# A change to a kernel

A Trainium2 kernel in raw Bass. Each change is traced through the code before it is run; then its result is given, and at the end why.

## The inputs

The reference program's inputs, by name, type and shape:

~~~text
x: float32 [4, 512, 512]
ctx_2048: float32 [4, 64, 512]
mask_BxSxS2_ff0: float32 [4, 512, 64]
g_xattn: float32 [2]
g_ffn: float32 [2]
L0_xattn_wq: float32 [512, 2048]
L0_xattn_wk: float32 [512, 512]
L0_xattn_wv: float32 [512, 512]
L0_xattn_wo: float32 [2048, 512]
L0_xattn_wk_ctx: float32 [512, 512]
L0_xattn_wv_ctx: float32 [512, 512]
L0_xattn_q_norm_w: float32 [128]
L0_xattn_k_norm_w: float32 [128]
L0_ffn_gate_w: float32 [16, 512]
L0_ffn_w_gate: float32 [16, 512, 352]
L0_ffn_w_up: float32 [16, 512, 352]
L0_ffn_w_down: float32 [16, 352, 512]
L0_ffn_sw_gate: float32 [512, 704]
L0_ffn_sw_up: float32 [512, 704]
L0_ffn_sw_down: float32 [704, 512]
L1_xattn_wq: float32 [512, 512]
L1_xattn_bq: float32 [512]
L1_xattn_wk: float32 [512, 512]
L1_xattn_bk: float32 [512]
L1_xattn_wv: float32 [512, 512]
L1_xattn_bv: float32 [512]
L1_xattn_wo: float32 [512, 512]
L1_xattn_bo: float32 [512]
L1_ffn_w1: float32 [2048, 512]
L1_ffn_g1: float32 [512]
L1_ffn_w2: float32 [2048, 512]
L1_ffn_g2: float32 [512]
L1_ffn_w3: float32 [512, 2048]
L1_ffn_g3: float32 [2048]
~~~

## The kernel

This version passes the check below. Parts that the changes do not touch are left out, as marked.

~~~python
from contextlib import ExitStack
import numpy as np
import concourse.bass as bass
from concourse import mybir
F32 = mybir.dt.float32
F32R = mybir.dt.float32r
BF16 = mybir.dt.bfloat16
F16 = mybir.dt.float16
I32 = mybir.dt.int32
ALU = mybir.AluOpType
ACT = mybir.ActivationFunctionType
AX = mybir.AxisListType
P = 128
B = 4
L = 512
D = 512
KD = D // P
NT = B * L // P
BT = L // P
T = 64
HD = 128
KVH = 4
GH = 4
KEYS = T + L
E = 16
TOPK = 4
I = 352
IS = 704
# ... lines 29 to 40 left out
class Chain:
    def __init__(self, eng, sem):
        self.eng, self.sem, self.before, self.count = eng, sem, 0, 0
    def base(self, before):
        self.before, self.count = before, 0
# ... lines 46 to 48 left out
    def order(self):
        self.eng.wait_ge(self.sem, self.before + self.count)
class Scope:
# ... lines 52 to 57 left out
    def sb(self, name, shape, dt=F32):
        return self.ctx.enter_context(self.nc.sbuf_tensor(f"{self.stage}_{name}", shape, dt))
    def ps(self, name, shape, dt=F32):
        return self.ctx.enter_context(self.nc.psum_tensor(f"{self.stage}_{name}", shape, dt))
    def sem(self, name):
        self.sems.append(self.nc.alloc_semaphore(f"{self.stage}_{name}"))
        return self.sems[-1]
def hold(eng):
    eng.nop(nofuse=True)
def mm3(pe, out, lhs_hi, lhs_lo, rhs_hi, rhs_lo, first, last):
    pe.matmul(out, lhs_hi, rhs_lo, start=first, stop=False)
    pe.matmul(out, lhs_lo, rhs_hi, start=False, stop=False)
    return pe.matmul(out, lhs_hi, rhs_hi, start=False, stop=last)
def attention0_stage(nc, x, ident, tri, gates, xT, xh, xl, next_weights, next_loaded, xn_dram, x_in, ctx_in, wq_in, wk_in, wv_in, wo_in, wkc_in, wvc_in, qw_in, kw_in, g_xattn, g_ffn,
                     consts, kctx_dram, vctx_dram, ffn_in, tern_dram, total_dram, mean):
    PE_ORDER = {"last": "W0 W1 W2 W3 R0 P0 P1 V0 R1 P2 V1 P3 V2 R2 P4 V3 R3 V4", -3: "Z0 Z1 R0 R1 R2 R3 C0 C1",
                -2: "k0 k1 q0 q1 H0 q2 q3 H1",
                -1: "k0 k1 G0 K T R q0 q1 q2 q3",
                "first": "S0 S1 k0 k1 G1 S2 R q0 S3 q1 K T q2 q3",
                0: "S0 W0 W1 S1 W2 W3 P0 k0 k1 S2 R P1 V0 q0 P2 V1 S3 P3 K V2 q1 T P4 V3 q2 V4 q3",
                1: "S0 W0 W1 S1 W2 W3 P0 k0 k1 S2 R P1 V0 S3 K q0 T V1 q1 q2 q3",
                2: "S0 W0 W1 S1 W2 W3 P0 k0 k1 S2 R P1 V0 q0 S3 P2 V1 K q1 T V2 q2 q3",
                3: "S0 W0 W1 S1 W2 W3 P0 k0 k1 S2 R P1 V0 q0 P2 V1 S3 P3 K V2 q1 T V3 q2 q3"}
# ... lines 81 to 94 stand in the diff
    BEGIN, END = -3, SLOTS + 2
# ... lines 96 to 101 stand in the diff
    AHEAD = {"S": 0, "W": -2, "k": 2, "P": -1, "V": -1, "K": 1, "T": 1, "q": 2, "R": 5}
    def steps(order, s):
        kind = s if s < 0 else "first" if s == 0 else "last" if s == SLOTS else s % BT
# ... lines 105 to 113 left out
    def bank_order(firsts):
        taken = []
        for s in range(BEGIN, END):
            for name, i in steps(PE_ORDER, s):
# ... lines 118 to 124 left out
                elif live(s, AHEAD[name]):
                    taken.append((name, s + AHEAD[name], i))
        return {use: (n % 2, taken[n - 2] if n > 1 else None) for n, use in enumerate(taken)}
    A_USE = bank_order("WkVqCG")
    TR_USE = bank_order("PKTZRH")
# ... lines 130 to 146 left out
    def tile(t):
        return t + 1
    def opened(t):
        return t + 2
    def batch(t):
        return t // BT + 1
    def head(h):
        return lambda t: GH * t + h + 1
    def turn(kt):
        return lambda t: 14 * (t // BT) + (0, 2, 5, 9)[t % BT] + kt + 1
# ... lines 157 to 160 left out
    def until(eng, sem, count, t, m):
        if m is not None:
            assert count(t) > 0
            eng.wait_ge(sem, count(t) + (count(t + PERIOD) - count(t)) * m)
        elif count(t) > 0:
            eng.wait_ge(sem, count(t))
    def keys(t):
        return T + P * (t % BT + 1)
    def par(t):
        return t // BT % 2
    with ExitStack() as ctx:
        s_ = Scope(nc, ctx, "a0")
# ... lines 173 to 175 left out
        wkvh = s_.sb("wkvh", [P, KD, 2 * HD], F32R)
        wkvl = s_.sb("wkvl", [P, KD, 2 * HD], F32R)
        cw = {n: s_.sb(f"cos_{n}", [P, BT, HD]) for n in "qk"}
        sw = {n: s_.sb(f"sin_{n}", [P, BT, 2, HD // 2]) for n in "qk"}
        kw = s_.sb("kw", [P, HD])
        causal = s_.sb("causal", [P, P], BF16)
# ... lines 182 to 199 stand in the diff
        ssc, msc, src = (s_.sb(n, [P, 2, KVH]) for n in ("ssc", "msc", "src"))
        nmax, rs, rec = (s_.sb(n, [P, 2, GH]) for n in ("nmax", "rs", "rec"))
        pw = s_.sb("pw", [P, 2, 512])
# ... lines 203 to 207 left out
        wrow = sq[:].rearrange("p h d -> p (h d)")[:, 0:2 * HD].rearrange("p (j d) -> p j d", j=2)
        ctx_raw = qa[:].rearrange("p u h d -> p (u h d)")[:, 0:2 * D].rearrange("p (t d) -> p t d", t=2)
        wkv = pw[:].rearrange("p u n -> p (u n)").rearrange("p (k a n) -> p k a n", k=KD, a=2)
        even, odd = (pr[u][:].rearrange("p h n -> p (h n)") for u in range(2))
# ... lines 212 to 224 stand in the diff
        TR = s_.ps("TR", [P, 2, 512])
        A = s_.ps("A", [P, 2, 512])
        ctx_loaded, tab_loaded, raw_loaded = s_.sem("ctx_loaded"), s_.sem("tab_loaded"), s_.sem("raw_loaded")
# ... lines 228 to 231 left out
        late_ready = s_.sem("late_ready")
        ident_loaded, causal_loaded, gates_loaded, tri_loaded = (s_.sem(n) for n in ("ident_loaded", "causal_loaded", "gates_loaded", "tri_loaded"))
        x_loaded = [s_.sem(f"x_loaded{b}") for b in range(B)]
        x_stats, x_var, x_rstd, xn_ready, xn_turned, xT_ready, gates_ready = (s_.sem(n) for n in (
            "x_stats", "x_var", "x_rstd", "xn_ready", "xn_turned", "xT_ready", "gates_ready"))
        whi_ready, wlo_ready, xhi_ready, xlo_ready = (s_.sem(n) for n in ("whi_ready", "wlo_ready", "xhi_ready", "xlo_ready"))
        s_full, o_full, wo_full, q_full, kv_full, ck_full, cv_full = (s_.sem(n) for n in (
            "s_full", "o_full", "wo_full", "q_full", "kv_full", "ck_full", "cv_full"))
# ... lines 240 to 245 stand in the diff
        ck_sq, ck_sum, ck_done, ck_ms, ck_rs, ck_ready, ck_copied, cv_copied = (s_.sem(n) for n in (
            "ck_sq", "ck_sum", "ck_done", "ck_ms", "ck_rs", "ck_ready", "ck_copied", "cv_copied"))
        ck_stored, cv_stored, ck_loaded, cv_loaded = (s_.sem(n) for n in ("ck_stored", "cv_stored", "ck_loaded", "cv_loaded"))
# ... lines 249 to 256 left out
        SPLIT = KEYS // 2
# ... lines 258 to 261 left out
            return slice(t % PERIOD * P, (t % PERIOD + 1) * P)
        def key_cols(t):
# ... lines 264 to 269 stand in the diff
                def load_pair(g, dst, first_in, second_in, sem):
                    for a, src in enumerate((first_in, second_in)):
                        sp.dma_start(dst[:, :, a], src[:, bass.ds(g * HD, HD)].rearrange("(k p) n -> p k n", p=P)).then_inc(sem, 16)
                def load_q(g):
                    sp.dma_start(raw[:], wq_in[:, bass.ds(g * GH * HD, GH * HD)].rearrange("(k p) n -> p k n", p=P)).then_inc(raw_loaded, 16)
                def load_o(g):
                    sp.dma_start(raw[:], wo_in[bass.ds(g * GH * HD, GH * HD), :].rearrange("(k p) n -> p k n", p=P)).then_inc(raw_loaded, 16)
# ... lines 277 to 283 left out
                    sp.dma_start(tern_piece(n // FFN_PIECES, n % FFN_PIECES), tern[:, n % 2]).then_inc(tern_stored[n % 2], 16)
                def load_x(b):
# ... lines 286 to 295 stand in the diff
                def store_values(c):
                    sp.wait_ge(cv_copied, c + 1)
                    sp.dma_start(vctx_dram[c * P:(c + 1) * P], vc[:, c]).then_inc(cv_stored, 16)
# ... lines 299 to 308 left out
                sp.dma_start(causal_in, consts["causal"]).then_inc(causal_loaded, 16)
                for k in range(KD):
                    sp.dma_start(wvc[k], wvc_in[k * P:(k + 1) * P]).then_inc(wvc_loaded, 16)
                sp.dma_start(graw[:, :, 0], g_xattn.partition_broadcast(P), allow_slow_non_contiguous=True).then_inc(gates_loaded, 16)
                sp.dma_start(graw[:, :, 1], g_ffn.partition_broadcast(P), allow_slow_non_contiguous=True).then_inc(gates_loaded, 16)
                for b in range(1, B):
# ... lines 315 to 322 left out
                load_piece(0)
                load_piece(1)
# ... lines 325 to 330 stand in the diff
                sp.wait_ge(cv_stored, 32)
                for s in range(SLOTS):
# ... lines 333 to 340 stand in the diff
                        if s % PERIOD == 3:
                            sp.wait_ge(wlo_ready, 8 * g)
# ... lines 343 to 363 left out
                    if s == NEXT_WEIGHTS_SLOT:
                        sp.wait_ge(xlo_ready, s + 4)
                        for j, (src, pieces) in enumerate(zip(next_weights, ([(0, IS)], [(IS // P * P, IS), (0, IS // P * P)]))):
                            for k in range(KD):
                                at = L + j * IS
                                for lo, hi in pieces:
                                    sp.dma_start(xT[:, k, at:at + hi - lo], src[k * P:(k + 1) * P, lo:hi]).then_inc(next_loaded[j][k], 16)
# ... lines 371 to 388 left out
            def _(act):
                act.wait_ge(ident_loaded, 16)
                act.activation(ident_b[:], ident[:], ACT.Copy).then_inc(half_ready, 1)
                def do(name, i, s, m):
                    if name == "z":
                        act.wait_ge(ctx_turned, i + 1)
                        act.activation(ctxT[i], TR[:, TR_USE["Z", i, 0][0]].rearrange("p (k t) -> p k t", k=KD),
                                       ACT.Copy).then_inc(ctx_copied, 1)
                    if name == "r" and s < SLOTS and row(s, 5, i) is not None:
                        t = row(s, 5, i)
                        act.wait_ge(xn_turned, t + 1)
                        act.activation(xT[:, :, tok(t)], TR[:, TR_USE["R", t, 0][0]].rearrange("p (k t) -> p k t", k=KD),
                                       ACT.Copy).then_inc(xT_ready, 1)
                    if name == "u" and (s == BEGIN or s % PERIOD == PERIOD - 3):
                        t = 0 if s == BEGIN else s + 3
                        if live(t, 0):
                            act.wait_ge(wkv_loaded, 32 * (t // PERIOD + 1))
                            until(act, kv_full, tile, t - 1, m)
                            act.activation(wkvh[:], wkv.rearrange("p k a n -> p k (a n)"), ACT.Copy).then_inc(kvh_ready, 1)
                    if name == "c":
# ... lines 409 to 411 left out
                        act.activation(csq, A[:, A_USE["C", i, 0][0]].rearrange("p (h d) -> p h d", h=KVH), ACT.Square).then_inc(ck_sq, 1)
                    if name == "h":
                        act.wait_ge(ck_turned, i + 1)
                        act.activation(kcT[:, i], TR[:, TR_USE["H", i, 0][0]].rearrange("p (h n) -> p h n", h=KVH), ACT.Copy).then_inc(ck_copied, 1)
                    if name == "d":
                        act.wait_ge(cv_full, i + 1)
                        act.activation(vc[:, i], A[:, A_USE["G", i, 0][0]], ACT.Copy).then_inc(cv_copied, 1)
# ... lines 419 to 425 stand in the diff
                    if name == "L" and s == SLOTS:
                        act.wait_ge(xT_ready, PERIOD + BT)
                        for k in (0, 2):
                            act.activation(xh[:, k:k + 2], xT[:, k:k + 2, 0:L], ACT.Copy).then_inc(xh_ready, 1)
                    if name == "w" and (s == BEGIN or s % PERIOD in (1, PERIOD - 2)):
                        part = 1 if s % PERIOD == 1 else 0
                        t = 0 if s == BEGIN else s + (2, -1)[part]
                        if live(t, 0):
                            until(act, raw_loaded, loads(part), t, m)
                            until(act, (q_full, wo_full)[part], (tile, opened)[part], t - 1, m)
                            for k in range(KD):
                                act.activation(whi[:, part, k], raw[:, k], ACT.Copy).then_inc(whi_ready, 1)
# ... lines 438 to 441 left out
                    if name == "x" and live(s, 3):
# ... lines 443 to 446 left out
                        act.activation(xch[:, t % 2], xT[:, :, tok(t)], ACT.Copy).then_inc(xhi_ready, 1)
                    if name == "e" and live(s, 0):
# ... lines 449 to 454 left out
                    if name == "n" and live(s, 0):
                        h = ACT_HEAD
                        until(act, s_rec, head(h), s, m)
                        act.activation(pr[s % 2][:, h, 0:keys(s)], pr[s % 2][:, h, 0:keys(s)], ACT.Copy,
                                       scale=rec[:, s % 2, h:h + 1]).then_inc(p_act, 1)
                    if name == "g" and live(s, -1):
                        t = s - 1
# ... lines 462 to 471 stand in the diff
                        act.activation(oth[:], A[:, A_USE["V", t, 0][0]], ACT.Copy).then_inc(o_hi, 1)
                    if name == "k" and live(s, 1):
                        t = s + 1
                        until(act, k_turned, tile, t, m)
                        act.activation(kT_hi[:, par(t), key_cols(t)], TR[:, TR_USE["K", t, 0][0], 0:P], ACT.Copy).then_inc(kT_ready, 1)
                    if name == "t" and live(s, 1):
                        t = s + 1
                        until(act, q_turned, tile, t, m)
                        act.activation(qT_hi, TR[:, TR_USE["T", t, 0][0]], ACT.Copy).then_inc(qT_ready, 1)
                    if name == "v" and live(s, 2):
                        t = s + 2
                        bank = A[:, A_USE["k", t, 0][0]]
# ... lines 484 to 491 stand in the diff
                        if t == 0:
                            act.wait_ge(tab_ready, TABLES)
                        act.activation(sq[:, 0:GH], A[:, A_USE["q", t, 0][0]].rearrange("p (h d) -> p h d", h=GH),
                                       ACT.Square).then_inc(q_sq, 1)
                walk(act, ACT_ORDER, do)
            @block.vector
# ... lines 498 to 509 stand in the diff
                        if t >= PERIOD:
                            ve.wait_ge(wo_done, SLOTS - PERIOD + t - PERIOD + 1)
# ... lines 512 to 518 left out
                    if name == "X" and row(s, 5, i) is not None:
# ... lines 520 to 526 left out
                        ve.tensor_scalar(xn[:, u], x[:, t % PERIOD], mv[:, u, 0:1], rstd[:, u:u + 1], ALU.subtract, ALU.mult).then_inc(xn_ready, 1)
                    if name == "r":
# ... lines 529 to 531 left out
                        ve.tensor_copy(xT[:, :, tok(t)], S[:, i].rearrange("p (k t) -> p k t", k=KD)).then_inc(xT_ready, 1)
                    if name == "L" and s == SLOTS + 1:
                        for n, k in enumerate((0, 2)):
                            ve.wait_ge(xh_ready, n + 1)
                            ve.tensor_tensor(xl[:, k:k + 2], xT[:, k:k + 2, 0:L], xh[:, k:k + 2].bitcast(F32), ALU.subtract).then_inc(xl_ready, 1)
                    if name == "b":
                        ve.wait_ge(kw_loaded, 16)
                        ve.tensor_scalar(kw[:], wrow[:, 1], float(np.sqrt(np.float32(HD))), None, ALU.mult).then_inc(tab_ready, 1)
                        ve.wait_ge(tab_ready, 3)
                    if name == "u":
                        ve.wait_ge(kvh_ready, 1)
                        ve.tensor_tensor(wkvl[:], wkv.rearrange("p k a n -> p k (a n)"), wkvh[:].bitcast(F32), ALU.subtract).then_inc(kvl_ready, 1)
                    if name == "w":
# ... lines 545 to 547 left out
                        ve.tensor_tensor(cw[q][:], cw["q"][:], wr.unsqueeze(1).broadcast_to([P, BT, HD]), ALU.mult).then_inc(tab_ready, 1)
                        swapped = wr.rearrange("p (s d) -> p s d", s=2)[:, ::-1, :].unsqueeze(1).broadcast_to([P, BT, 2, HD // 2])
                        ve.tensor_tensor(sw[q][:], sw["q"][:], swapped, ALU.mult).then_inc(tab_ready, 1)
                        if i == 1:
                            ve.wait_ge(causal_loaded, 16)
                            ve.tensor_copy(causal[:], causal_in).then_inc(tab_ready, 1)
                            ve.wait_ge(tab_ready, TABLES)
                    if name == "c":
                        ve.wait_ge(ck_sq, i + 1)
                        ve.tensor_reduce(ssc[:, i], csq, AX.X, ALU.add).then_inc(ck_sum, 1)
                        ve.tensor_tensor(kc[:, i], A[:, A_USE["C", i, 0][0]].rearrange("p (h d) -> p h d", h=KVH),
                                         kw[:].unsqueeze(1).broadcast_to([P, KVH, HD]), ALU.mult).then_inc(ck_done, 1)
                    if name == "M" and live(s, 0):
                        until(ve, s_full, head(i), s, m)
                        ve.tensor_reduce(nmax[:, s % 2, i:i + 1], pair(s, i), AX.X, ALU.max, negate=True).then_inc(s_max, 1)
                    if name == "j" and s == TOTAL_SLOT and i == 0:
                        ve.wait_ge(piece_used, PIECES)
                        ve.tensor_reduce(thr[:], sabs[:].rearrange("p (j o) -> p j o", j=3), AX.X, ALU.add).then_inc(total_ready, 1)
                    if name == "j" and s == TOTAL_SLOT + 1 and i == 0:
                        ve.wait_ge(total_loaded, 16)
                        ve.tensor_reduce(mean[:], pw[:, 0, 0:3 * P].rearrange("p (q j) -> p j q", j=3), AX.X, ALU.add).then_inc(mean_ready, 1)
# ... lines 569 to 574 left out
                    if name == "j" and (s, i) in TERNS:
# ... lines 576 to 583 left out
                        ve.scalar_tensor_tensor(tern[:, u], pw[:, u], thr[:, j:j + 1], below, ALU.is_gt, ALU.subtract).then_inc(piece_used, 1)
                    if name == "N" and live(s, 0):
# ... lines 586 to 588 left out
                            until(ve, s_rec, head(i), s, m)
                            ve.tensor_scalar(pr[s % 2][:, i, 0:keys(s)], pr[s % 2][:, i, 0:keys(s)], rec[:, s % 2, i:i + 1], None,
                                             ALU.mult).then_inc(p_dve, 1)
# ... lines 592 to 598 stand in the diff
                        until(ve, kT_ready, tile, t, m)
                        ve.tensor_tensor(kT_lo[:, par(t), key_cols(t)], TR[:, TR_USE["K", t, 0][0], 0:P], kT_hi[:, par(t), key_cols(t)].bitcast(F32),
                                         ALU.subtract).then_inc(kT_lo_ready, 1)
                    if name == "t" and live(s, 1) and i == 0:
                        t = s + 1
                        until(ve, qT_ready, tile, t, m)
                        ve.tensor_tensor(qT_lo, TR[:, TR_USE["T", t, 0][0]], qT_hi.bitcast(F32), ALU.subtract).then_inc(qT_lo_ready, 1)
                    if name == "D" and live(s, -2):
# ... lines 607 to 611 left out
                        ve.scalar_tensor_tensor(xi, A[:, A_USE["W", t, 0][0]], gates[:, 0:1], xi, ALU.mult, ALU.add).then_inc(wo_done, 1)
                    if name == "B" and live(s, -1):
                        t = s - 1
                        until(ve, o_hi, tile, t, m)
                        ve.tensor_tensor(otl[:], A[:, A_USE["V", t, 0][0]], oth[:].bitcast(F32), ALU.subtract).then_inc(o_lo, 1)
                    if name == "v" and live(s, 2):
                        t = s + 2
                        bank = A[:, A_USE["k", t, 0][0]]
                        until(ve, kv_act, tile, t, m)
                        ve.tensor_tensor(qa[:, t % 2, GH], bank[:, 0:HD], cw["k"][:, t % BT], ALU.mult)
                        until(ve, q_add, tile, t - 2, m)
                        ve.tensor_tensor(qb[:, t % 2, GH].rearrange("p (s d) -> p s d", s=2),
                                         bank[:, 0:HD].rearrange("p (s d) -> p s d", s=2)[:, ::-1, :],
                                         sw["k"][:, t % BT], ALU.mult).then_inc(kv_done, 1)
                    if name == "E" and live(s, 2):
# ... lines 627 to 629 left out
                        ve.tensor_reduce(ssq[:, t % 2], sq[:], AX.X, ALU.add).then_inc(q_sum, 1)
# ... lines 631 to 633 left out
                        ve.tensor_tensor(qb[:, t % 2, 0:GH].rearrange("p h (s d) -> p h s d", s=2),
                                         bank.rearrange("p (h s d) -> p h s d", h=GH, s=2)[:, :, ::-1, :],
                                         sw["q"][:, t % BT:t % BT + 1].broadcast_to([P, GH, 2, HD // 2]), ALU.mult).then_inc(q_rot, 1)
                walk(ve, DVE_ORDER, do)
            @block.gpsimd
            def _(pool):
                pool.wait_ge(tab_ready, 2)
                def do(name, i, s, m):
# ... lines 642 to 645 left out
                    if name == "w" and (s == BEGIN or s % PERIOD in (1, PERIOD - 2)):
                        part = 1 if s % PERIOD == 1 else 0
                        t = 0 if s == BEGIN else s + (2, -1)[part]
                        if live(t, 0):
                            for k in range(KD):
                                until(pool, whi_ready, chunk(part, k), t, m)
                                pool.tensor_tensor(wlo[:, part, k], raw[:, k], whi[:, part, k].bitcast(F32),
                                                   ALU.subtract).then_inc(wlo_ready, 1)
                    if name == "x" and live(s, 3):
                        t = s + 3
                        until(pool, xhi_ready, tile, t, m)
                        pool.tensor_tensor(xcl[:, t % 2], xT[:, :, tok(t)], xch[:, t % 2].bitcast(F32), ALU.subtract).then_inc(xlo_ready, 1)
# ... lines 658 to 674 left out
                    if name == "u" and s % PERIOD == PERIOD - 3:
                        t = s + 3
                        if live(t, 0):
                            pool.wait_ge(kvh_ready, t // PERIOD + 1)
                            pool.tensor_tensor(wkvl[:], wkv.rearrange("p k a n -> p k (a n)"), wkvh[:].bitcast(F32), ALU.subtract).then_inc(kvl_ready, 1)
                    if name == "c":
                        pool.wait_ge(ck_sum, i + 1)
                        pool.tensor_tensor(msc[:, i], ssc[:, i], heps[:, 0:KVH], ALU.add).then_inc(ck_ms, 1)
                        pool.wait_ge(ck_ms, i + 1)
                        pool.tensor_tensor(src[:, i], msc[:, i], mhalf[:, 0:KVH], ALU.pow).then_inc(ck_rs, 1)
                        pool.wait_ge(ck_done, i + 1)
                        pool.wait_ge(ck_rs, i + 1)
                        pool.tensor_tensor(kc[:, i], kc[:, i], src[:, i].unsqueeze(2).broadcast_to([P, KVH, HD]), ALU.mult).then_inc(ck_ready, 1)
                walk(pool, POOL_ORDER, do)
            @block.tensor
            def _(pe):
# ... lines 691 to 693 left out
                def bank_of_A(name, t, s, m):
                    bank, before = A_USE[name, t, 0]
                    if before is not None:
                        sem, count = {"W": (wo_done, tile), "V": (o_lo, tile), "q": (q_rot, tile), "k": (kv_done, tile),
                                      "C": (ck_done, tile), "G": (cv_copied, tile)}[before[0]]
                        until(pe, sem, count, before[1], m)
                    return A[:, bank]
# ... lines 701 to 707 stand in the diff
                def do(name, i, s, m):
                    if name == "Z":
                        pe.wait_ge(ctx_loaded, 16)
# ... lines 711 to 721 left out
                    if name == "G":
                        pe.wait_ge(wvc_loaded, 16 * KD)
                        bank = bank_of_A("G", i, s, m)
                        for k in range(KD):
                            last = pe.matmul(bank, ctxT[i][:, k], wvc[k], start=k == 0, stop=k == KD - 1)
                        last.then_inc(cv_full, 1)
                    if name == "H":
                        pe.wait_ge(ck_ready, i + 1)
                        bank = bank_of_TR("H", i, 0, s, m)
                        for h in range(KVH):
                            last = pe.transpose(bank[:, h * P:(h + 1) * P], kc[:, i, h], ident[:])
                        last.then_inc(ck_turned, 1)
                    if name == "R" and row(s, 5, i) is not None:
                        t = row(s, 5, i)
                        pe.wait_ge(xn_ready, t + 1)
                        if s == SLOTS:
                            pe.wait_ge(s_exp, GH * SLOTS)
# ... lines 739 to 772 left out
                    if name == "k":
# ... lines 774 to 779 left out
                        for k in (2 * i, 2 * i + 1):
                            last = mm3(pe, bank, xch[:, t % 2, k], xcl[:, t % 2, k], wkvh[:, k], wkvl[:, k], k == 0, k == KD - 1)
                        if i == 1:
                            last.then_inc(kv_full, 1)
                    if name == "q":
# ... lines 785 to 788 left out
                        last = mm3(pe, A[:, A_USE["q", t, 0][0]], xch[:, t % 2, i], xcl[:, t % 2, i], whi[:, 0, i], wlo[:, 0, i],
# ... lines 790 to 792 left out
                    if name == "P":
# ... lines 794 to 798 left out
                        for h in range(GH):
                            if last_block(t, i):
                                last = pe.transpose(bank[0:T, h * P:(h + 1) * P], pr[t % 2][:, h, i * P:i * P + T], ident[:])
                            else:
                                last = pe.transpose(bank[:, h * P:(h + 1) * P], pr[t % 2][:, h, i * P:(i + 1) * P], ident[:])
                        last.then_inc(p_turned, 1)
# ... lines 805 to 822 stand in the diff
                        pe.transpose(bank[:, 0:P], qa[:, t % 2, GH], ident[:]).then_inc(k_turned, 1)
                    if name == "T":
                        until(pe, q_ready, tile, t, m)
                        bank = bank_of_TR("T", t, 0, s, m)
                        for h in range(GH):
# ... lines 828 to 830 left out
def ffn0_front_stage(nc, x, ident, tri, gates, xT, xh, xl, w_loaded, gate_in, consts, sd_in, ex_raw, ex_loaded, ex_weights,
# ... lines 832 to 845 left out
    with ExitStack() as ctx:
# ... lines 847 to 886 left out
        DN = s.ps("DN", [P, 2, 512])
# ... lines 888 to 899 left out
        flat = lambda t: t[:].rearrange("p t e -> p (t e)")
        def late(t):
# ... lines 902 to 906 left out
        def weight_pieces():
            first = [(0, 0, slice(0, P))] + [(0, k, slice(0, IS)) for k in range(1, KD)] + [(0, 0, slice(P, IS))]
# ... lines 909 to 913 left out
        with nc.Block() as block:
            @block.sync
            def _(sp):
# ... lines 917 to 931 left out
                for i in range(NT):
                    if i == NT - BT:
                        sp.wait_ge(gu_full, NI * B)
# ... lines 935 to 952 left out
            def _(pe):
                def turn(i):
                    pe.wait_ge(xn_ready, i - BT + 1)
                    if i >= BT + 2:
                        pe.wait_ge(copied, i - BT - 1)
                    for k in range(KD):
                        last = pe.transpose(DN[:, i % 2, k * P:(k + 1) * P], ring[:, i % RING, k * P:(k + 1) * P], ident[:])
                    last.then_inc(turned, 1)
# ... lines 961 to 1313 left out
def experts_stage(nc, ident, xn_dram, y_dram, y_stored, wg_in, wu_in, wd_in, raw, loaded, ids, slot_weight, xg, gathered, eo, added, load_next,
# ... lines 1315 to 1322 left out
    with ExitStack() as ctx:
        s = Scope(nc, ctx, "e")
        whi, wlo, xgh, xgl, sil, midh, midl = homes["sbuf"]
        TR, GUP, MID, DN = homes["psum"]
# ... lines 1327 to 1357 left out
        with nc.Block() as block:
# ... lines 1359 to 1416 left out
            def _(pe):
                def turn(e):
                    pe.wait_ge(gathered[e % 2], 16 * NS * (e // 2 + 1))
                    if e >= 1:
                        pe.wait_ge(x_lo, e)
                    for t in range(NS):
                        for k in range(KD):
                            last = pe.transpose(TR[:, t, k * P:(k + 1) * P], xg[:, e % 2, t, k * P:(k + 1) * P], ident[:])
                    last.then_inc(x_turned, 1)
# ... lines 1426 to 1697 left out
def attention1_ffn1_homes(nc, kept, right, sb):
    def at_right(name, shape, dt=F32):
        return right.enter_context(nc.sbuf_tensor(name, shape, dt, side="right"))
# ... lines 1701 to 1731 left out
def attention1_ffn1_stage(nc, x, x_loaded, ident, gates, wT, sq, bq, gsw, gbo, mask, kbd, vbd, g12, g3, w12T, w3T, at, out, prefetch, homes):
    PE_ORDER = "S0 U0 P0 Q0 P1 V0 K0 T0 V1 Y0"
    ACT_ORDER = "q0 t0 i0 t1 c0 v0 k0 e0 O0"
    DVE_ORDER = "D0 o0 M0 b0 x0 N0 Y0 m0"
# ... lines 1736 to 1792 left out
    with ExitStack() as ctx:
        s_ = Scope(nc, ctx, "af")
        (cx, xq, xqT, qs, qT, p, pT, o, oq, oqT, y, floor, vbias, stats, mv, var, root, unroot, rec, sx, pm, inv, reco, so) = (homes[n] for n in (
            "cx xq xqT qs qT p pT o oq oqT y floor vbias stats mv var root unroot rec sx pm inv reco so").split())
# ... lines 1797 to 1810 left out
        p_turned, p_copied, o_full, o_ready, oq_ready, oq_turned, oq_copied, y_full, y_ready = (s_.sem(n) for n in (
# ... lines 1812 to 2064 left out
                        ve.tensor_scalar(f_xqT[:, u].rearrange("p k t -> p (k t)"), f_TB[later(TB_USE["T", s, 0])][:], BIG, None,
                                         ALU.subtract).then_inc(f_xq_copied, 1)
# ... lines 2067 to 2231 left out
def build(nc, a, consts, out):
    with ExitStack() as ctx:
        def sb(scope, name, shape, dt=F32):
            return scope.enter_context(nc.sbuf_tensor(name, shape, dt))
# ... lines 2236 to 2242 left out
        kctx_dram = nc.dram_tensor("ctx_keys", (KVH, HD, B * T), F32).ap()
        vctx_dram = nc.dram_tensor("ctx_values", (B * T, KVH * HD), F32).ap()
# ... lines 2245 to 2247 left out
        with nc.sbuf_tensor("expert_out", OUT, F32, side="right") as eo, nc.sbuf_tensor("expert_raw", RAW, F32, side="right") as raw:
            pass
        rows = ctx.enter_context(ExitStack())
        xT = rows.enter_context(nc.sbuf_tensor("xT", [P, KD, B * L], F32, side="right"))
        xh, xl = (rows.enter_context(nc.sbuf_tensor(q, [P, KD, L], F32R, side="right")) for q in ("xh", "xl"))
# ... lines 2253 to 2262 left out
        with ExitStack() as layer:
# ... lines 2264 to 2285 left out
            bridge.enter_context(nc.sbuf_tensor("expert_out_kept", OUT, F32, side="right"))
            bridge.enter_context(nc.sbuf_tensor("expert_raw_kept", RAW, F32, side="right"))
            with ExitStack() as experts:
# ... lines 2289 to 2293 left out
                psum = [experts.enter_context(nc.psum_tensor(f"e_{q}", shape, F32)) for q, shape in (
# ... lines 2295 to 2305 left out
        with ExitStack() as weights:
# ... lines 2307 to 2310 left out
            g3 = weights.enter_context(nc.sbuf_tensor("g3", [P, F1], F32, side="right"))
# ... lines 2312 to 2360 left out
~~~

## The check

Each version is built for the chip and then run in the instruction-level simulator with its race detector on. The run must end, and the outputs must be finite and agree with the reference within bounds. A version can fail by a data race, a semaphore race, a deadlock, NaN or inf, wrong values, a read of memory that it has not written, or a refusal by the build. The simulator fills memory that was never written with NaN and refuses most reads of bytes that still belong to an earlier tile.

## Change 1, to the kernel above

~~~diff
--- before.py
+++ after.py
@@ -81,14 +81,14 @@
     ACT_ORDER = {"last": "g0 g1 g2 g3 g4 o L", -3: "z0 z1 r0 r1 r2 r3 x u w c0",
                  -2: "c1 x v h0 f h1",
                  -1: "x v d0 k t r f l y",
-                 "first": "x e0 e1 v d1 r e2 n e3 k t f",
-                 0: "x e0 j0 e1 g0 j1 v e2 r g1 n g2 j2 e3 g3 k t g4 o f",
-                 1: "x e0 j0 e1 g0 j1 v u e2 r g1 n w j2 e3 k t o f",
-                 2: "w x e0 j0 e1 g0 j1 v e2 r g1 n j2 e3 g2 k t o f",
-                 3: "x e0 l j0 e1 g0 j1 v e2 r g1 n g2 j2 e3 g3 k t o f"}
-    DVE_SLOT = "M0 M1 N0 L D X l v M2 N1 N2 j0 j1 M3 N3 k t B E A"
-    DVE_ORDER = {"last": "A0 A1 X0 D X1 r0 A2 X2 r1 A3 X3 r2 r3 B", -3: "A0 A1 X0 A2 X1 A3 X2 X3 b u c0 w0 c1 w1", -2: "v A E", -1: "z v X k t E A l", "first": DVE_SLOT,
-                 0: DVE_SLOT, 1: DVE_SLOT, 2: "M0 M1 N0 L D X v M2 N1 N2 j0 M3 N3 k t j1 B E A", 3: DVE_SLOT}
+                 "first": "x e0 e1 V2 V1 v d1 r V e2 n e3 k t f",
+                 0: "x e0 j0 e1 g0 j1 v e2 r V g1 n g2 j2 e3 g3 k t g4 o f",
+                 1: "x e0 j0 e1 g0 j1 v u e2 r V g1 n w j2 e3 k t o f",
+                 2: "w x e0 j0 e1 g0 j1 v e2 r V g1 n j2 e3 g2 k t o f",
+                 3: "x e0 l j0 e1 g0 j1 v e2 r V g1 n g2 j2 e3 g3 k t o f"}
+    DVE_SLOT = "M0 M1 N0 L D G0 X l v M2 N1 G1 N2 V j0 G2 M3 G3 N3 k t j1 G4 B E A"
+    DVE_ORDER = {"last": "A0 A1 X0 D G0 X1 G1 r0 A2 G2 X2 r1 G3 A3 X3 G4 r2 r3 B", -3: "A0 A1 X0 A2 X1 A3 X2 X3 b u c0 w0 c1 w1", -2: "v A E", -1: "v X k t E A l", "first": "M0 M1 N0 X V2 V1 v M2 N1 N2 V M3 N3 k t E A",
+                 0: DVE_SLOT, 1: DVE_SLOT, 2: "M0 M1 N0 L D G0 X v M2 N1 G1 N2 V j0 M3 G2 N3 k t j1 B E A", 3: DVE_SLOT}
     POOL_ORDER = {"last": "r0 r1 r2 r3", -3: "r0 r1 r2 r3 x w c0", -2: "x c1 r", -1: "q x r", "first": "x q p0 p1 r",
                   0: "x q p0 p1 r", 1: "x q p0 u p1 w r", 2: "w q x p0 p1 r", 3: "x q p0 p1 r"}
     SLOTS, PERIOD = KVH * B * BT, B * BT
@@ -96,6 +96,7 @@
     NEXT_WEIGHTS_SLOT = SLOTS - 5
     TABLES = 8
     NH = GH + 1
+    VRING, BLOCKS = 8, BT + 1
     ACT_HEAD, DVE_HEAD = 2, 3
     def live(s, ahead):
         return 0 <= s + ahead < SLOTS
@@ -182,18 +183,21 @@
         ident_b = s_.sb("ident_b", [P, P], BF16)
         xch = s_.sb("xch", [P, 2, KD, P], F32R)
         xcl = s_.sb("xcl", [P, 2, KD, P], F32R)
-        vf = s_.sb("vf", [P, 2, BT + 1, HD])
+        v_hi = s_.sb("v_hi", [P, VRING, HD], F32R)
+        v_raw = s_.sb("v_raw", [P, 3, HD])
+        kc_in = s_.sb("kc_in", [P, T])
         xn = s_.sb("xn", [P, 2, D])
         stats, mv = s_.sb("stats", [P, 2, 6]), s_.sb("mv", [P, 2, 2])
         veps, rstd = s_.sb("veps", [P, 2]), s_.sb("rstd", [P, 2])
         graw = s_.sb("graw", [P, 2, 2])
-        kT = s_.sb("kT", [P, 2, KEYS])
+        kT_hi = s_.sb("kT_hi", [P, 2, KEYS], F32R)
         qa = s_.sb("qa", [P, 2, NH, HD])
         qb = s_.sb("qb", [P, 2, NH, HD])
         sq = s_.sb("sq", [P, NH, HD])
-        qT = s_.sb("qT", [P, 2, GH * P])
+        qT_hi = s_.sb("qT_hi", [P, GH * P], F32R)[:]
+        late_hi = s_.sb("late_hi", [P, GH * T], F32R)[:]
         pr = [s_.sb("pr_even", [P, GH, KEYS - P]), s_.sb("pr_odd", [P, GH, KEYS])]
-        pT = s_.sb("pT", [P, 2, GH * P])
+        pT_hi = s_.sb("pT_hi", [P, 2, GH * P], F32R)
         oth = s_.sb("oth", [P, GH * P], F32R)
         otl = s_.sb("otl", [P, GH * P], F32R)
         ssq, msq, srq = (s_.sb(n, [P, 2, NH]) for n in ("ssq", "msq", "srq"))
@@ -212,13 +216,14 @@
         ctxT = [home.rearrange("p (k n) -> p k n", k=KD) for home in (even[:, 0:D], tern[:].rearrange("p u n -> p (u n)").bitcast(F32))]
         csq = even[:, 2 * D:3 * D].rearrange("p (h d) -> p h d", h=KVH)
         wkc = odd[:, 0:KD * D].rearrange("p (k n) -> p k n", k=KD)
-        wvc = (pT[:, 0], pT[:, 1], vf[:, 1, 0:KVH].rearrange("p j d -> p (j d)"), kT[:, 1, 0:D])
-        q_and_late = qT
-        kc = q_and_late[:].rearrange("p t (h d) -> p t h d", h=KVH)
-        pT_late = q_and_late[:, 1, 0:GH * T]
-        causal_in = kT[:, 0, KEYS - P:KEYS]
-        (kT_hi, qT_hi), (kT_lo, qT_lo) = ((flat[:, 0:2 * KEYS].rearrange("p (u n) -> p u n", u=2), flat[:, 2 * KEYS:2 * KEYS + GH * P])
-                                          for flat in (home[:].rearrange("p k n -> p (k n)") for home in (xh, xl)))
+        wvc = [xT[:, k, 3 * L:3 * L + D] for k in range(KD)]
+        kc = xT[:, 0:2, 2 * L:2 * L + D].rearrange("p t (h d) -> p t h d", h=KVH)
+        causal_in = xT[:, 2, 2 * L:2 * L + P]
+        of_xh, of_xl = (home[:].rearrange("p k n -> p (k n)") for home in (xh, xl))
+        pT_lo = of_xh[:, 0:2 * GH * P].rearrange("p (u n) -> p u n", u=2)
+        v_lo = of_xh[:, 2 * GH * P:2 * GH * P + VRING * HD].rearrange("p (j d) -> p j d", j=VRING)
+        kT_lo = of_xl[:, 0:2 * KEYS].rearrange("p (u n) -> p u n", u=2)
+        qT_lo, late_lo = of_xl[:, 2 * KEYS:2 * KEYS + GH * P], of_xl[:, 2 * KEYS + GH * P:2 * KEYS + GH * P + GH * T]
         kcT = odd[:, 0:2 * D].rearrange("p (t h n) -> p t h n", t=2, h=KVH)
         vc = odd[:, 2 * D:4 * D].rearrange("p (t n) -> p t n", t=2)
         S = s_.ps("S", [P, 4, 512])
@@ -240,6 +245,7 @@
         p_turned, q_turned, k_turned, ck_turned = (s_.sem(n) for n in ("p_turned", "q_turned", "k_turned", "ck_turned"))
         s_max, s_exp, s_rec, p_act, p_dve, p_pool = (s_.sem(n) for n in ("s_max", "s_exp", "s_rec", "p_act", "p_dve", "p_pool"))
         pT_ready, o_hi, o_lo, wo_done = (s_.sem(n) for n in ("pT_ready", "o_hi", "o_lo", "wo_done"))
+        pT_lo_ready, v_hi_ready, v_lo_ready = (s_.sem(n) for n in ("pT_lo_ready", "v_hi_ready", "v_lo_ready"))
         qT_ready, kT_ready = s_.sem("qT_ready"), s_.sem("kT_ready")
         qT_lo_ready, kT_lo_ready, ckT_ready, ckT_lo_ready = (s_.sem(n) for n in ("qT_lo_ready", "kT_lo_ready", "ckT_ready", "ckT_lo_ready"))
         kv_act, kv_done = s_.sem("kv_act"), s_.sem("kv_done")
@@ -264,6 +270,12 @@
             return slice(T + t % BT * P, T + (t % BT + 1) * P)
         def last_block(t, i):
             return i == t % BT + 1
+        def block_at(t, i):
+            return BLOCKS * (t // BT) + i
+        def upper_half(ap):
+            return ap.rearrange("p (h q) -> p h q", h=GH)[:, :, T:P]
+        def by_head(ap):
+            return ap.rearrange("p (h q) -> p h q", h=GH)
         with nc.Block() as block:
             @block.sync
             def _(sp):
@@ -286,10 +298,10 @@
                     sp.dma_start(x[:, b * BT:(b + 1) * BT], x_in[b].rearrange("(t p) d -> p t d", p=P)).then_inc(x_loaded[b], 16)
                 def load_keys(n):
                     rows_of = slice(n % B * T, (n % B + 1) * T)
-                    sp.dma_start(kT[:, n % 2, 0:T], kctx_dram[n // B, :, rows_of]).then_inc(ck_loaded, 16)
+                    sp.dma_start(kc_in[:], kctx_dram[n // B, :, rows_of]).then_inc(ck_loaded, 16)
                 def load_values(n):
                     rows_of = slice(n % B * T, (n % B + 1) * T)
-                    sp.dma_start(vf[0:T, n % 2, 0], vctx_dram[rows_of, n // B * HD:(n // B + 1) * HD]).then_inc(cv_loaded, 16)
+                    sp.dma_start(v_raw[0:T, BLOCKS * n % 3], vctx_dram[rows_of, n // B * HD:(n // B + 1) * HD]).then_inc(cv_loaded, 16)
                 def store_keys(c):
                     sp.wait_ge(ck_copied, c + 1)
                     sp.dma_start(kctx_dram.rearrange("h d n -> d h n")[:, :, c * P:(c + 1) * P], kcT[:, c]).then_inc(ck_stored, 16)
@@ -325,6 +337,7 @@
                 store_keys(1)
                 store_values(0)
                 sp.wait_ge(cv_stored, 16)
+                sp.wait_ge(late_ready, 1)
                 load_values(0)
                 store_values(1)
                 sp.wait_ge(ck_stored, 32)
@@ -333,8 +346,8 @@
                     g = s // PERIOD + 1
                     if s % BT == 1 and live(s, BT - 1):
                         t = batch_next(s)
-                        if t >= 2 * BT:
-                            sp.wait_ge(o_full, tile(t - BT - 1))
+                        sp.wait_ge(ckT_lo_ready, t // BT)
+                        sp.wait_ge(v_lo_ready, block_at(t, 0) - 2)
                         load_keys(t // BT)
                         load_values(t // BT)
                     if g < KVH:
@@ -419,7 +432,7 @@
                     if name == "l" and live(s, 1):
                         t = s + 1
                         act.wait_ge(ck_loaded, 16 * batch(t))
-                        act.activation(kT_hi[:, par(t), 0:T], kT[:, par(t), 0:T], ACT.Copy).then_inc(ckT_ready, 1)
+                        act.activation(kT_hi[:, par(t), 0:T], kc_in[:], ACT.Copy).then_inc(ckT_ready, 1)
                     if name == "y":
                         act.wait_ge(gates_loaded, 32)
                         act.activation(gates[:], graw[:].rearrange("p l s -> p (l s)"), ACT.Tanh).then_inc(gates_ready, 1)
@@ -462,10 +475,9 @@
                         until(act, p_turned, turn(i), t, m)
                         bank = TR[:, TR_USE["P", t, i][0]]
                         if last_block(t, i):
-                            act.activation(pT_late[0:T].rearrange("p (h q) -> p h q", h=GH), bank[0:T].rearrange("p (h q) -> p h q", h=GH)[:, :, T:P],
-                                           ACT.Copy).then_inc(pT_ready, 1)
+                            act.activation(by_head(late_hi[0:T]), upper_half(bank[0:T]), ACT.Copy).then_inc(pT_ready, 1)
                         else:
-                            act.activation(pT[:, i % 2], bank, ACT.Copy).then_inc(pT_ready, 1)
+                            act.activation(pT_hi[:, i % 2], bank, ACT.Copy).then_inc(pT_ready, 1)
                     if name == "o" and live(s, -1):
                         t = s - 1
                         until(act, o_full, tile, t, m)
@@ -484,8 +496,21 @@
                         until(act, kv_full, tile, t, m)
                         until(act, q_sum, tile, t - 1, m)
                         act.activation(sq[:, GH], bank[:, 0:HD], ACT.Square)
-                        act.activation(vf[T:P, par(t), t % BT], bank[0:T, HD:2 * HD], ACT.Copy)
-                        act.activation(vf[0:T, par(t), t % BT + 1], bank[T:P, HD:2 * HD], ACT.Copy).then_inc(kv_act, 1)
+                        j = block_at(t, t % BT)
+                        if j > 1:
+                            act.wait_ge(v_lo_ready, j - 1)
+                        act.activation(v_raw[T:P, j % 3], bank[0:T, HD:2 * HD], ACT.Copy)
+                        act.activation(v_raw[0:T, (j + 1) % 3], bank[T:P, HD:2 * HD], ACT.Copy).then_inc(kv_act, 1)
+                    if name == "V" and live(s, 2 - i):
+                        t = s + 2 - i
+                        until(act, kv_act, tile, t, m)
+                        if t % BT == 0:
+                            act.wait_ge(cv_loaded, 16 * batch(t))
+                        for block_of in (t % BT, BT) if t % BT == BT - 1 else (t % BT,):
+                            j = block_at(t, block_of)
+                            if j >= VRING:
+                                act.wait_ge(o_full, tile(BT * ((j - VRING) // BLOCKS) + BT - 1))
+                            act.activation(v_hi[:, j % VRING], v_raw[:, j % 3], ACT.Copy).then_inc(v_hi_ready, 1)
                     if name == "f" and live(s, 2):
                         t = s + 2
                         until(act, q_full, tile, t, m)
@@ -498,12 +523,26 @@
             def _(ve):
                 ve.memset(mhalf[:], -0.5).then_inc(tab_ready, 1)
                 ve.memset(heps[:], HD * 1e-6).then_inc(tab_ready, 1)
-                for u in range(2):
-                    ve.memset(vf[T:P, u, BT], 0.0).then_inc(late_ready, 1)
+                ve.memset(v_raw[:], 0.0).then_inc(late_ready, 1)
+                for late in (late_hi, late_lo):
+                    ve.memset(late[T:P].bitcast(F32), 0.0).then_inc(late_ready, 1)
                 def do(name, i, s, m):
-                    if name == "z":
-                        ve.wait_ge(ck_turned, 2)
-                        ve.memset(pT_late, 0.0).then_inc(late_ready, 1)
+                    if name == "G" and live(s, -1) and i <= (s - 1) % BT + 1:
+                        t = s - 1
+                        until(ve, pT_ready, turn(i), t, m)
+                        bank = TR[:, TR_USE["P", t, i][0]]
+                        if last_block(t, i):
+                            ve.tensor_tensor(by_head(late_lo[0:T]), upper_half(bank[0:T]), by_head(late_hi[0:T]).bitcast(F32),
+                                             ALU.subtract).then_inc(pT_lo_ready, 1)
+                        else:
+                            ve.tensor_tensor(pT_lo[:, i % 2], bank, pT_hi[:, i % 2].bitcast(F32), ALU.subtract).then_inc(pT_lo_ready, 1)
+                    if name == "V" and live(s, 2 - i):
+                        t = s + 2 - i
+                        for block_of in (t % BT, BT) if t % BT == BT - 1 else (t % BT,):
+                            j = block_at(t, block_of)
+                            ve.wait_ge(v_hi_ready, j + 1)
+                            ve.tensor_tensor(v_lo[:, j % VRING], v_raw[:, j % 3], v_hi[:, j % VRING].bitcast(F32),
+                                             ALU.subtract).then_inc(v_lo_ready, 1)
                     if name == "A" and row(s, 6, i) is not None:
                         t = row(s, 6, i)
                         u = t % 2
@@ -592,7 +631,7 @@
                     if name == "l" and live(s, 1) and (s + 1) % BT == 0:
                         t = s + 1
                         ve.wait_ge(ckT_ready, batch(t))
-                        ve.tensor_tensor(kT_lo[:, par(t), 0:T], kT[:, par(t), 0:T], kT_hi[:, par(t), 0:T].bitcast(F32),
+                        ve.tensor_tensor(kT_lo[:, par(t), 0:T], kc_in[:], kT_hi[:, par(t), 0:T].bitcast(F32),
                                          ALU.subtract).then_inc(ckT_lo_ready, 1)
                     if name == "k" and live(s, 1):
                         t = s + 1
@@ -701,7 +740,7 @@
                 def bank_of_TR(name, t, i, s, m):
                     bank, before = TR_USE[name, t, i]
                     if before is not None:
-                        sem, count = {"P": (pT_ready, turn(before[2])), "T": (qT_lo_ready, tile), "K": (kT_lo_ready, tile),
+                        sem, count = {"P": (pT_lo_ready, turn(before[2])), "T": (qT_lo_ready, tile), "K": (kT_lo_ready, tile),
                                       "Z": (ctx_copied, tile), "R": (xT_ready, tile), "H": (ck_copied, tile)}[before[0]]
                         until(pe, sem, count, before[1], m)
                     return TR[:, bank]
@@ -805,18 +844,15 @@
                     if name == "V":
                         if i == 0:
                             bank_of_A("V", t, s, m)
-                            until(pe, kv_done, tile, t + 1 if t % BT < BT - 1 else t, m)
+                            pe.wait_ge(v_lo_ready, block_at(t, t % BT + 1) + 1)
                             if t == 0:
                                 pe.wait_ge(late_ready, 3)
-                            if t % BT == 0:
-                                until(pe, cv_loaded, lambda v: 16 * batch(v), t, m)
-                        until(pe, pT_ready, turn(i), t, m)
-                        bank = A[:, A_USE["V", t, 0][0]]
+                        until(pe, pT_lo_ready, turn(i), t, m)
+                        bank, j = A[:, A_USE["V", t, 0][0]], block_at(t, i) % VRING
                         if last_block(t, i):
-                            pe.matmul(bank.rearrange("p (h q) -> p h q", h=GH)[:, :, T:P], vf[:, par(t), i],
-                                      pT_late.rearrange("p (h q) -> p h q", h=GH), start=False, stop=True).then_inc(o_full, 1)
+                            mm3(pe, upper_half(bank), v_hi[:, j], v_lo[:, j], by_head(late_hi), by_head(late_lo), False, True).then_inc(o_full, 1)
                         else:
-                            pe.matmul(bank, vf[:, par(t), i], pT[:, i % 2], start=i == 0, stop=False)
+                            mm3(pe, bank, v_hi[:, j], v_lo[:, j], pT_hi[:, i % 2], pT_lo[:, i % 2], i == 0, False)
                     if name == "K":
                         until(pe, q_ready, tile, t, m)
                         bank = bank_of_TR("K", t, 0, s, m)
~~~

### Trace

1. Hunks in order.
- Orders: `V` and `G` join the ACT and DVE strings; `z` leaves DVE; "first" gets its own DVE string.
- Constants: `VRING, BLOCKS = 8, 5`.
- Tiles: `vf`, `kT`, `qT`, `pT` go; `v_hi`, `v_raw`, `kc_in`, `kT_hi`, `qT_hi`, `late_hi`, `pT_hi` come.
- Homes: `wvc`, `kc`, `causal_in` move to `xT`; `pT_lo`, `v_lo` live in `xh`; `kT_lo`, `qT_lo`, `late_lo` in `xl`.
- Semaphores: `pT_lo_ready`, `v_hi_ready`, `v_lo_ready`.
- Helpers; SP loads into `kc_in` and `v_raw` with new waits.
- ACT `l`, `g`, `v`, new `V`; DVE memsets, new `G` and `V`, `l`.
- PE: TR banks wait on `pT_lo_ready`; `V` uses `mm3`.

2. Space and views. Old tiles per partition: 5120 + 4608 + 4096 + 4096 = 17920 bytes. New: 4096 + 1536 + 256 + 4608 + 2048 + 1024 + 4096 = 17664, so no growth. `xh` holds 2048 columns: 1024 for `pT_lo` plus 8·128 for `v_lo`, exactly 2048. `xl`: 1152 + 512 + 256 = 1920. Both fit.

3. `v_raw` ring of three. Block j sits at j%3. Tile t writes rows T:P of j and rows 0:T of j+1. The former owners are j-3 and j-2, so `v_lo_ready >= j-1` is required, and `act.wait_ge(v_lo_ready, j - 1)` states it. For t=0 and t=1 the slots 0, 1, 2 have no owner. For t=2 (j=2) slot 0 is rewritten after one lo block. For t=4, j=5: the wait is 4, blocks 0..3. ACT's own reads precede because `v_lo` waits on `v_hi_ready`. The ring is safe.

4. DMA into the ring. `load_values(n)` writes rows 0:T of slot 5n%3, former owner 5n-3; the wait is `block_at(t, 0) - 2` = 5n-2. For n=1 the wait is 3, met by tiles 0 to 2 in slot 0 through `V2 V1 ... V`; SP is at s=1. The last, n=15, waits 73. For n=0, `sp.wait_ge(late_ready, 1)` puts the DMA after the memset. `kc_in` is refilled only after `ckT_lo_ready >= n`, which follows both readers. Since each load waits for the consumption of the previous one, `cv_loaded` and `ck_loaded` never have two loads in flight.

5. Does block 4 read unwritten rows? Rows T:P of block 4 are never written for that block; slot 1 holds tile 1's rows for j=4, finite, and the memset of `v_raw` covers every byte. They meet `late_hi[T:P]` and `late_lo[T:P]`, both zeroed, with PE waiting `late_ready` 3 = one memset plus two. Zero times finite is zero.

6. `v_hi` ring of eight. ACT waits `o_full` for the last tile of batch (j-8)//5. j=8 (t=7, slot 5) needs `o_full` 4, given by `V4` in slot 4. j=13 (t=11, slot 9) needs 8, given in slot 8. The tightest case always leaves one slot. `v_lo` at j follows `v_hi_ready`, so it inherits this wait. PE's `V` at i=0 waits for block t%4+1: for t=0 that is `v_lo_ready` 2, for t=3 it is 5. Every block read has arrived.

7. `pT_hi`, `pT_lo`, `late`. `pT_hi[i%2]` is rewritten after `p_turned` of block i, and PE issues `V(i-2)` before `P(i)` in every string ("P1 V0 ... P2 V1 ... P3 V2 ... P4 V3"). The Trainium skill's TensorE page says matmuls start and complete in program order, so the turn implies the read is over. The late buffer is single: the next tile's `P` follows the whole previous `V`. DVE follows ACT by `pT_ready`.

8. Could a TR bank wait deadlock? At s=4, TR uses are P0 R P1 P2 P3 K T P4. P3 needs G1, K needs G2, T needs G3, P4 needs `k`. DVE runs "G1 N2 V j0 G2 M3 G3 N3 k t j1 G4 B". M3 needs S3, which PE issues before P3 and after V1, needing G1 only. ACT's `g3` follows `e3`, which follows M3. G4 follows `t`. At s=1, T needs P1's G1, early. At s=2, P2 follows S3, and DVE has M3 before G2. No cycle is formed.

9. Slot 64. DVE: X0 D G0 X1 G1 r0 A2 G2 X2 r1 G3 A3 X3 G4. PE: R0 P0 P1 V0 R1 P2 V1 P3 V2 R2 P4 V3 R3 V4. R1 needs X1, before G1; R2 needs X2, after G2, whose P2 precedes R2; R3 needs X3, before G4, whose P4 precedes R3. It drains.

10. Slot 0. ACT: V2 V1 before `v`, as `v` of t=2 waits `v_lo_ready` 1. DVE also has V2 V1 before `v`. V2 needs `cv_loaded` 16, from a store of `d0` in slot -1; `store_values(1)`, needing `d1`, comes after the load. No circle. Slot 0 drops D, L, B, `l`, which have no live work there; whether `j` has any is in lines left out.

11. Moved homes. `wvc` in xT columns 1536..2047, `kc` and `causal_in` in 1024..1535. The first `r` on tile 8 is at s=3, tile 12 at s=7. ACT has by then waited `ck_turned` 2 and `cv_full` 2, and `tab_ready` 8 covers the causal copy. Earlier users of these columns, if any, would stand in left-out lines.

12. `xh` is rewritten by ACT `L`, after `o` in "last": `o` waits `o_full` 64, so all PE reads of `pT_lo`, `v_lo` and `late_lo` are over, and DVE's writes before them. DVE's `xl` write waits `xh_ready`. Safe.

13. Operand check. G takes one PSUM and one SBUF input, both at partition 0. `upper_half` gives 4×64, matching `by_head`. The memset of F32R bytes goes through `bitcast(F32)`. The three products cover hi·lo, lo·hi, hi·hi with start only on block 0's first.

14. Weighing: the riskiest access is the three-slot `v_raw` with ACT, DVE and DMA, closed by the waits j-1 and 5n-2. No fault was reached; remaining doubt lies in unseen users of `xT` and `xl` and in builder rules for F32R memsets. The forecast is a pass.

Verdict before the run: it passes the check (chance of passing: 80 in 100).

### Result

The version passed the check. It also gave the right result on a Trainium2 chip.

## Why change 1 passed

A near version deadlocked:

~~~text
DeadlockException: Deadlock detected!
simulate(): machine quiescent with 18 timeline(s) still parked — deadlock:
  Core 0: PE is stuck at I-14878 (Matmult, kernel.py:68): a0_pT_lo_ready (Sem162) is 219 
~~~

From that version to this one:

~~~diff
--- before.py
+++ after.py
@@ -88,5 +88,5 @@
                  3: "x e0 l j0 e1 g0 j1 v e2 r V g1 n g2 j2 e3 g3 k t o f"}
     DVE_SLOT = "M0 M1 N0 L D G0 X l v M2 N1 G1 N2 V j0 G2 M3 G3 N3 k t j1 G4 B E A"
-    DVE_ORDER = {"last": "A0 A1 X0 D X1 r0 A2 X2 r1 A3 X3 r2 r3 B", -3: "A0 A1 X0 A2 X1 A3 X2 X3 b u c0 w0 c1 w1", -2: "v A E", -1: "v X k t E A l", "first": "M0 M1 N0 X V2 V1 v M2 N1 N2 V M3 N3 k t E A",
+    DVE_ORDER = {"last": "A0 A1 X0 D G0 X1 G1 r0 A2 G2 X2 r1 G3 A3 X3 G4 r2 r3 B", -3: "A0 A1 X0 A2 X1 A3 X2 X3 b u c0 w0 c1 w1", -2: "v A E", -1: "v X k t E A l", "first": "M0 M1 N0 X V2 V1 v M2 N1 N2 V M3 N3 k t E A",
                  0: DVE_SLOT, 1: DVE_SLOT, 2: "M0 M1 N0 L D G0 X v M2 N1 G1 N2 V j0 M3 G2 N3 k t j1 B E A", 3: DVE_SLOT}
     POOL_ORDER = {"last": "r0 r1 r2 r3", -3: "r0 r1 r2 r3 x w c0", -2: "x c1 r", -1: "q x r", "first": "x q p0 p1 r",
~~~

PE now needs the low half of every softmax block before its product: `until(pe, pT_lo_ready, turn(i), t, m)`. Only DVE's `G`, guarded by `live(s, -1)`, supplies it, so tile 63 is served in slot 64, under the "last" string.

The near version's "last" string, "A0 A1 X0 D X1 r0 A2 ...", holds no `G`. Each batch gives 2 + 3 + 4 + 5 = 14 increments and 16 batches give 224; without tile 63's five blocks the total is 219. PE's `V0` there wants turn(0) of tile 63: 14·15 + 9 + 0 + 1 = 220. The message shows PE parked at a Matmult with `a0_pT_lo_ready` at 219; the wanted 220 comes from the code.

The passing string, "D G0 X1 G1 r0 A2 G2 X2 r1 G3 A3 X3 G4", carries all five and reaches 224. Their places hold too: each `G` comes after work that PE's string "R0 P0 P1 V0 R1 P2 V1 P3 V2 R2 P4 V3 R3 V4" can finish first. X2 follows G2, but P2 precedes R2. G4 follows X3, and nothing before it waits on R3.

The deciding rule comes from the code, and the message confirms it: where a semaphore's increments come from steps named in the order strings, a wait on it is met only if the order strings schedule every increment it counts. The chip run was also correct.

The trace in hindsight. Step 9 decided it: it walked slot 64 and found G0 to G4 interleaved with X and R, the place where the near version stopped. It did not count `pT_lo_ready` to 224, though. Step 14 names the `v_raw` ring as the riskiest access, while the near version fell on the order string; the ring's waits do recount, j-1 and 5n-2, with 73 for n=15.

The sums 17920 and 17664, the `v_hi` waits 4 and 8, and the bank order at s=4 also recount. 

Steps 10 and 11 leaned on left-out lines: the `j` work in slot 0, `row`, and other users of `xT`. The result settles those doubts, and the F32R memsets, for this version.

To carry over. When a change adds a semaphore whose increments come from steps named in per-slot order strings, count its total over every string, the drain slot's included, against the largest value any wait asks for, then check the interleaving there.
